# A change to a kernel

A Trainium2 kernel in Tile. Each change is traced through the code before it is run; then its result is given, and at the end why.

## The reference

~~~python
import numpy as np
import jax
import jax.numpy as jnp
def _softmax(x, axis=-1):
    return jax.nn.softmax(x, axis=axis)
def _gelu(x):
    return jax.nn.gelu(x, approximate=True)
def _silu(x):
    return jax.nn.silu(x)
def _sigmoid(x):
    return jax.nn.sigmoid(x)
def _layernorm(x, axis=-1, eps=1e-5):
    m = jnp.mean(x, axis=axis, keepdims=True)
    v = jnp.var(x, axis=axis, keepdims=True)
    return (x - m) / jnp.sqrt(v + eps)
def _scatter_add(tgt, idx, src, axis=0):
    return tgt.at[idx].add(src)
def _segment_sum(src, seg, n):
    return jax.ops.segment_sum(src, seg, n)
kernel_name = 'mk_gnn_preln_d1_gnn_64_194223'
def setup_inputs(seed: int = 0):
    np.random.seed(seed)
    _w = jnp.asarray
    def _rec_inputs():
        import jax
        import jax.numpy as jnp
        _gk = jax.random.key(seed)
        x = -0.000202 + 1 * jax.random.normal(jax.random.fold_in(_gk, 1), (100000, 64), jnp.float32)
        _s = jax.random.randint(jax.random.fold_in(_gk, 2), (1600000,), 0, 100000, jnp.int32)
        _d = jax.random.randint(jax.random.fold_in(_gk, 3), (1600000,), 0, 100000, jnp.int32)
        _loop = jnp.arange(100000, dtype=jnp.int32)
        src = jnp.concatenate([_s, _d, _loop])
        dst = jnp.concatenate([_d, _s, _loop])
        _o = jnp.argsort(dst, stable=True)
        src = src[_o]
        dst = dst[_o]
        return x, src, dst
    x, src, dst = _rec_inputs()
    def _L0_gnn_setup():
        import jax, jax.numpy as jnp
        import numpy as np
        V = 100000
        E = 1600000
        C_IN = 64
        C_OUT = 64
        key = jax.random.key(seed)
        k1, k2, k3, k4, k5 = jax.random.split(key, 5)
        features = jax.random.normal(k1, (V, C_IN), dtype=jnp.float32)
        src = jax.random.randint(k2, (E,), 0, V, dtype=jnp.int32)
        tgt = jnp.sort(jax.random.randint(k3, (E,), 0, V, dtype=jnp.int32))
        W = jax.random.normal(k4, (C_OUT, 2 * C_IN), dtype=jnp.float32) * (1.0 / np.sqrt(2 * C_IN))
        b = jax.random.normal(k5, (C_OUT,), dtype=jnp.float32) * 0.01
        return {'features': features, 'src': src, 'tgt': tgt, 'W': W, 'b': b}
    _L0_gnn_all = _L0_gnn_setup()
    _L0_gnn_in = {k: v for k, v in _L0_gnn_all.items() if k in ('W', 'b', )}
    del _L0_gnn_all
    return {
        "x": x,
        "src": src,
        "dst": dst,
        "L0_gnn_W": _L0_gnn_in["W"],
        "L0_gnn_b": _L0_gnn_in["b"],
    }
def reference(x, src, dst, L0_gnn_W, L0_gnn_b):
    import jax
    import jax.numpy as jnp
    def _L0_gnn_ref(features, src, tgt, W, b):
        import jax, jax.numpy as jnp
        import numpy as np
        V = 100000
        E = 1600000
        C_IN = 64
        C_OUT = 64
        num_v = features.shape[0]
        local = features[tgt]
        nbr = features[src]
        x = jnp.concatenate([local, nbr - local], axis=-1)
        y = jnp.einsum('ec,oc->eo', x, W) + b
        s = jax.ops.segment_sum(y, tgt, num_segments=num_v)
        cnt = jax.ops.segment_sum(jnp.ones((y.shape[0],), y.dtype), tgt, num_segments=num_v)
        cnt = cnt[:, None]
        return jnp.where(cnt > 0, s / jnp.maximum(cnt, 1.0), 0.0)
    h = jnp.maximum(_layernorm(x, axis=-1), 0.0)
    x = x + _L0_gnn_ref(h, src, dst, L0_gnn_W, L0_gnn_b)
    return x
~~~

## The kernel

This version passes the check below. Parts that the changes do not touch are left out, as marked.

~~~python
from contextlib import ExitStack, contextmanager, nullcontext
import numpy as np
import concourse.bacc as bacc
import concourse.bass as bass
import concourse.tile as tile
from concourse import mybir
from concourse._compat import with_exitstack
from concourse.bass import ds
from concourse.bass_utils import run_bass_kernel_spmd
from concourse.masks import make_identity
F32 = mybir.dt.float32
BF16 = mybir.dt.bfloat16
I32 = mybir.dt.int32
I16 = mybir.dt.int16
AF = mybir.ActivationFunctionType
ALU = mybir.AluOpType
AX = mybir.AxisListType
PSUM = bass.MemoryType.PSUM
DRAM = bass.MemoryType.DRAM
POOL = mybir.EngineType.Pool
SP = mybir.EngineType.SP
DVE = mybir.EngineType.DVE
PE = mybir.EngineType.PE
ACT = mybir.EngineType.Activation
P = 128
P = 128
EPS = 1e-5
J = 28
CHUNK = P * J
QUADS = 32, 32
LANES = len(QUADS)
KG = 4
JH = 7
LAG = 3
GATHER = 1150
FILL = 0.055
REST = 4
GAP = 5
DUE = 18
HELD = 3
HOTS = 3
KEPT = 3
JA = 16
W = 4
G = P // W
CH = 256
NT = CH // P
CS = 640
NB = CS // P
NR = 3
REACH = NR * P
SHIFT = CS - REACH
KS = 32
KW = 2 * KS
NO = CH // KS
NX = 2
SLOTS = NX * KS
SPILL = 48
JOIN = 4
BITS = 8
FETCH = 320
PAD = 64
D = 4
BIAS = 0x30000000
END = 0x3A000000
PIECES = 1024, 1024
HEAD = 10
AHEAD = 200
COUNTS = 1
GAIN = 2.0 ** 40
PART = 256
TG = 4
SEG = 32
CUTS = 0, 16, 48, 80, 104, 128
SL = 8
SUB = 8
GP = 4
def f32_of(bits):
    return float(np.array([bits], np.uint32).view(np.float32)[0])
def rows_of(v):
    return -(-(v + 2 * P) // (P * SUB)) * P * SUB
def nodes_per_step(npt):
    return max(t for t in range(4, 29, 4) if npt % t == 0)
def plan(v, e):
    wl = 1 << int(np.log2(33 * CH * 1.05))
    ew = wl - PAD
    nw = sum(QUADS) * W
    return wl, nw, -(-(e - nw * ew) // CHUNK)
@with_exitstack
def gnn_preln(ctx: ExitStack, tc, x, src_w, dst_w, src_p, dst_p, src_a, dst_a, wT, b, out, V, E):
    nc = tc.nc
    R, C = x.shape
    C1 = C + 1
    C3 = 3 * C
    CE = C3 + 1
    CT = C3 + 2
    NPT = R // P
    T = nodes_per_step(NPT)
    NL, _, EW = src_w.shape
    WL = EW + PAD
    BASES = [sum(QUADS[:l]) for l in range(NL)]
    SETS = sum(QUADS)
    NCB = -(-V // CS)
    NE = NCB + 1
    NG = -(-NCB // SL)
    FROM = [*CUTS, NE]
    LEAD = FROM[1]
    NSG = len(FROM) - 1
    KEEP = SEG // TG
    NTB = -(-NCB // TG)
    RT = max(R, NCB * CS)
    NCH = src_p.shape[0]
    NMT = -(-NCH // P)
    NF = src_a.shape[0]
    ASIDE = V + P
    assert NT == 2 and NB == 5 and W * KS == P and 2 * CE + NT <= 512
    assert 2 * C == P and SL % GP == 0 and NCB % GP and max(QUADS) <= G
    assert NCB % JOIN == 1 and SL % JOIN == 0 and SEG % TG == 0
    assert NE - FROM[-2] > 4 * GP and NSG > 1 and NTB - FROM[-2] // TG >= SEG // TG
    assert all(a % SL == 0 and 4 * GP <= z - a <= SEG for a, z in zip(FROM, FROM[1:]))
    consts = ctx.enter_context(tc.tile_pool(name="consts", bufs=1))
    dram = ctx.enter_context(tc.tile_pool(name="dram", bufs=1, space=DRAM))
    hb = dram.tile([R, C], F32, name="hb")
    h3 = dram.tile([RT, CT], BF16, name="h3")
    acc = dram.tile([R, C1], F32, name="acc")
    NBR = -(-(SETS * W + NCH) // P)
    shared = dram.tile([NBR * P, C1], F32, name="shared")
    shared_i = dram.tile([NBR * P, 1], I32, name="shared_i")
    base_f = dram.tile([NMT, P], F32, name="base_f")
    base_i = dram.tile([2, NMT, P], I32, name="base_i")
    wb_d = dram.tile([2, SETS * W, 1], I32, name="wb_d")
    LONG = P * WL + NT * P
    ksort = dram.tile([NL * LONG, 1], I32, name="ksort")
    sr_d = dram.tile([SETS, NCB, 2, P], I16, name="sr_d")
    dt_d = dram.tile([NG, P, SETS, SL * 2 * D], I16, name="dt_d")
    et_d = dram.tile([P, SETS, (NO + NX) * D], I16, name="et_d")
    xs_d = dram.tile([P, SETS, NX], I32, name="xs_d")
    part_d = dram.tile([SETS, P, W, NT * CE], F32, name="part_d")
    tables = dram.tile([NTB, P, TG, NB * CT], BF16, name="tables")
    ident = consts.tile([P, P], F32, name="ident")
    make_identity(nc, ident)
    identb = consts.tile([P, P], BF16, name="identb")
    nc.vector.tensor_copy(identb, ident)
    iota = consts.tile([P, P], F32, name="iota")
    nc.gpsimd.iota(iota, pattern=[[1, P]], base=0, channel_multiplier=0,
                   allow_small_or_imprecise_dtypes=True)
    eps = consts.tile([P, 1], F32, name="eps")
    nc.vector.memset(eps, EPS)
    w_mean = consts.tile([P, 2, C], F32, name="w_mean")
    w_own = consts.tile([P, 2, C], F32, name="w_own")
    nc.vector.memset(w_mean, 0.0)
    nc.vector.memset(w_own, 0.0)
    for i in range(2):
        nc.sync.dma_start(w_own[i * C:i * C + C, i], wT[:C])
        nc.sync.dma_start(w_mean[i * C:i * C + C, i], wT[C:])
    nc.vector.tensor_sub(w_own, w_own, w_mean)
    base_b = consts.tile([P, NMT * P], F32, name="base_b")
    base_r = consts.tile([1, NMT * P], I32, name="base_r")
    pcols = consts.tile([P, NR], F32, name="pcols")
    nc.gpsimd.iota(pcols, pattern=[[P, NR]], base=0, channel_multiplier=1,
                   allow_small_or_imprecise_dtypes=True)
    pcol = pcols[:, 0:1]
    inner = consts.tile([P, 1], F32, name="inner")
    nc.vector.tensor_scalar(inner, pcol, float(P - 1), None, op0=ALU.is_lt)
    wb_r = consts.tile([1, SETS * W], I32, name="wb_r")
    turns = consts.tile([1, 2], I32, name="turns")
    ones = consts.tile([P, 1], F32, name="ones")
    nc.vector.memset(ones, 1.0)
    onesb = consts.tile([P, 1], BF16, name="onesb")
    nc.vector.memset(onesb, 1.0)
    odd = consts.tile([P, 2 + 5 * LANES], F32, name="odd")
    nc.vector.memset(odd, 0.0)
    b_sb = consts.tile([P, C], F32, name="b_sb")
    nc.sync.dma_start(b_sb, b.to_broadcast([P, C]))
    b3 = consts.tile([3 * 32, 2, C], BF16, name="b3")
    nc.vector.memset(b3, 0.0)
    b_part = consts.tile([P, C], BF16, name="b_part")
    for i in range(3):
        nc.vector.tensor_copy(b_part, b_sb)
        nc.vector.tensor_sub(b_sb, b_sb, b_part)
        nc.vector.tensor_copy(b3[32 * i:32 * i + 1], b_part[32 * i:32 * i + 1, None, :].to_broadcast([1, 2, C]))
    ones3 = consts.tile([3 * 32, P], BF16, name="ones3")
    nc.vector.memset(ones3, 1.0)
    x_v = x.rearrange("(p t) c -> p t c", p=P)
    hb_v = hb.rearrange("(p t) c -> p t c", p=P)
    h3_v = h3[:R].rearrange("(p t) c -> p t c", p=P)
    acc_v = acc.rearrange("(p t) c -> p t c", p=P)
    out_v = out.rearrange("(p t) c -> p t c", p=P)
    turns_ps = ctx.enter_context(tc.tile_pool(name="turns_ps", bufs=1, space=PSUM))
    t32 = turns_ps.tile([P, (P + CH) // 2], I32, name="t32")
    turned = {P: t32.bitcast(I16)[:, :P], CH: t32.bitcast(I16)[:, P:]}
    with tc.tile_pool(name="once", bufs=1) as once:
        t16 = once.tile([P, P + CH], I16, name="t16")
# ... lines 194 to 198 left out
    lane_keys = [firsts.enter_context(tc.tile_pool(name="keys0", bufs=1, side="right")).tile([P, WL], F32, name="keys0")]
    def load_keys(l):
        nc.sync.dma_start(lane_keys[l].bitcast(I32)[:, :EW], dst_w[l])
    with tc.tile_pool(name="pre", bufs=2) as pre, tc.tile_pool(name="small", bufs=4) as small, \
            tc.tile_pool(name="pre_ps", bufs=1, space=PSUM) as pre_ps, \
            tc.tile_pool(name="st_ps", bufs=2, space=PSUM) as st_ps:
        xts = {}
        def load_x(t):
            if t < NPT:
                xts[t] = pre.tile([P, T, C], F32, name="xt", bufs=5)
                nc.sync.dma_start(xts[t], x_v[:, t:t + T])
        load_x(0)
        load_x(T)
        zeros = pre.tile([P, T, C1], F32, name="zeros", bufs=1)
# ... lines 213 to 217 left out
        least = small.tile([P, NMT], F32, name="least", bufs=1)
        most = small.tile([P, NMT], F32, name="most", bufs=1)
        nc.vector.memset(least, 0.0)
        nc.vector.memset(most, 0.0)
        def bounds(m):
            n = min(P, NCH - m * P)
            d = pre.tile([P, CHUNK], I32, name="d")
# ... lines 225 to 231 left out
            span = small.tile([P, NMT], F32, name="span", bufs=1)
# ... lines 233 to 235 left out
            l_ps = pre_ps.tile([NMT, 2, P], F32, name="l_ps")
            nc.tensor.transpose(l_ps[:, 0], least, ident)
            nc.tensor.transpose(l_ps[:, 1], most, ident)
            l_f = small.tile([NMT, P], F32, name="l_f", bufs=1)
            nc.vector.tensor_copy(l_f, l_ps[:, 0])
            l_i = small.tile([NMT, 2, P], I32, name="l_i", bufs=1)
# ... lines 242 to 248 left out
        def center(t):
            if t >= NPT:
                return
            load_x(t + 2 * T)
            xt = xts.pop(t)
            st = st_ps.tile([P, 5, T], F32, name="st", bufs=3)
            nc.vector.tensor_reduce(st[:, 0], xt, axis=AX.X, op=ALU.add)
            nc.vector.tensor_scalar_mul(st[:, 1], st[:, 0], 1.0 / C)
            nc.vector.tensor_sub(xt, xt, st[:, 1, :, None].to_broadcast([P, T, C]))
            sq = pre.tile([P, T, C], F32, name="sq", bufs=4)
            nc.scalar.activation(sq, xt, AF.Square)
            begun[t] = xt, st, sq
        center(0)
        for t in range(0, NPT, T):
# ... lines 263 to 268 left out
            parts = pre.tile([P, T, CT], BF16, name="parts", bufs=3)
# ... lines 270 to 281 left out
    with tc.tile_pool(name="few", bufs=1) as few, ExitStack() as early:
        rows = early.enter_context(tc.tile_pool(name="rows", bufs=3))
        index = early.enter_context(tc.tile_pool(name="index", bufs=2))
# ... lines 285 to 287 left out
        def pinned(to):
            traced = nc.cur_bb.bb.instructions
            end = traced[-1]
            yield
            assert nc.cur_bb.bb.instructions is traced
            k = len(traced)
            while traced[k - 1] is not end:
                k -= 1
            for i in traced[k:]:
                if i.engine == to.engine:
                    tc.add_manual_dep(i, to.name, mybir.DependencyInfo(mybir.DependencyClass.NoSync,
                                                                       mybir.DependencyReason.DATA), reason="pinned")
        def after(engine):
            return pinned(last[engine].ins) if engine in last else nullcontext()
        def number(at, engine, most):
            with after(engine):
                return nc.values_load(at, engines=[engine], min_val=0, max_val=most)
        def behind():
            return after(DVE)
        EDGE = P - KS
        def parted(edge, of):
            nc.vector.tensor_copy(edge[EDGE:], of[EDGE:])
            nc.vector.tensor_scalar(of[EDGE:], of[EDGE:], inner[EDGE:], None, op0=ALU.mult)
        def store(base, at, edge, part, n):
            assert cleared
            with after(SP):
                row = nc.values_load(base, engines=[SP], min_val=0, max_val=V)
                last[SP] = nc.sync.dma_start(shared[at], edge)
                nc.sync.dma_start(acc[ds(row + 1, n)].rearrange("(b p) c -> p b c", p=P), part)
# ... lines 317 to 319 left out
        def add_later(due, add):
            later.append((count[0] + due, add))
            later.sort(key=lambda of: of[0])
        def add_now(all_of_them=False):
            while later and cleared and (all_of_them or (later[0][0] <= count[0] and count[0] - count[1] >= GAP)):
                later.pop(0)[1]()
                count[1] = count[0]
        def one_hot(out, numbers, n):
            shape = [out.shape[0], out.shape[1], n // D, D]
            return nc.vector.tensor_tensor(out.rearrange("p k (a d) -> p k a d", d=D),
                                    numbers[:, :, None].to_broadcast(shape),
                                    turned[n].rearrange("p (a d) -> p a d", d=D)[:, None].to_broadcast(shape),
                                    ALU.is_equal)
        def chunks(n):
            def numbers(q):
                k = min(KG, n - q)
                at = slice(q, q + k)
                si = index.tile([P, KG, J], I32, name="si")
                di = index.tile([P, KG, J], I32, name="di", bufs=1)
# ... lines 339 to 342 left out
                rel = index.tile([P, KG, J], F32, name="rel", bufs=1)
                nc.vector.tensor_sub(rel[:, :k], di[:, :k], base_b[:, at][:, :, None].to_broadcast([P, k, J]))
                near = index.tile([P, KG, J, D], I16, name="near")
# ... lines 346 to 348 left out
            def addition(q, sums, edge):
                store(base_r[0:1, q:q + 1], slice(SETS * W + q, SETS * W + q + 1), edge[P - 1:], sums[:, None], P)
# ... lines 351 to 353 left out
            for k in range(n * parts + 1):
                q, part = divmod(k, parts)
                u = q % KG
                if q < n:
                    if u == 0 and part == 0:
                        si, near = ahead
                    hot = rows.tile([P, JH, P], BF16, name="hot", bufs=HOTS)
                    nb = rows.tile([P, JH, CT], BF16, name="nb", bufs=HOTS)
                    with behind():
                        one_hot(hot, near[:, u, part * JH:part * JH + JH], P)
                for j in range(JH):
# ... lines 365 to 370 left out
                    if before is not None and j == HELD:
                        ps = room["ps"].tile([P, 512], F32, name="gp")
                        with after(PE):
                            for i in range(JH):
                                last[PE] = nc.tensor.matmul(ps[:, :CE], lhsT=before[0][:, i], rhs=before[1][:, i, :CE],
                                                            start=i == 0, stop=i == JH - 1)
                        if before[2] == 0:
                            raw = rows.tile([P, parts, CE], F32, name="raw", bufs=2)
                        nc.scalar.copy(raw[:, before[2]], ps[:, :CE])
                        if before[2] == parts - 1:
                            done = before[3], raw
                    if done is not None and (j == HELD - 1 or j == JH - 1 and q == n):
                        sums = rows.tile([P, C1], F32, name="sums", bufs=LAG + 2)
                        edge = rows.tile([P, C1], F32, name="edge", bufs=LAG + 2)
# ... lines 385 to 392 left out
                    if q < n:
                        add_now()
                        yield True
                if u == KG - 2 and part == parts - 1 and q + 2 < n:
                    with behind():
                        ahead = numbers(q + 2)
                if q < n:
                    before = (hot, nb, part, q)
        def drain(events):
            for _ in events:
                pass
        def sort_lane(l, keys, piece, few, ps):
            PIECE = PIECES[l]
            whole = keys.bitcast(I32)
            wb = piece.tile([P, 4], F32, name="wb")
# ... lines 408 to 413 left out
            wb_i = piece.tile([P, 2], I32, name="wb_i")
            nc.vector.tensor_copy(wb_i, wb[:, 0:2])
            mine = slice(BASES[l] * W, (BASES[l] + QUADS[l]) * W)
            for x in range(2):
                for i in range(W):
                    nc.sync.dma_start(wb_d[x, mine].rearrange("(g i) o -> i g o", i=W)[i],
                                      wb_i[i * G:i * G + QUADS[l], x:x + 1])
            nc.sync.dma_start(wb_r[:, mine], wb_d[0, mine].rearrange("w o -> o w"))
            nc.sync.dma_start(shared_i[mine], wb_d[0, mine])
            scratch = piece.tile([P, 6, PART], I32, name="scratch", bufs=1)
# ... lines 424 to 439 left out
            def compare():
                if held:
                    lo, hi, tmp, _ = held.pop()
                    nc.vector.tensor_tensor(lo, tmp, hi, ALU.min)
                    last[DVE] = nc.vector.tensor_tensor(hi, tmp, hi, ALU.max)
            def exchange(lo, hi, tmp, *of):
                if held and any(a < y and x < z for a, z in of for x, y in held[0][3]):
                    compare()
                last[ACT] = nc.scalar.copy(tmp, lo)
                compare()
                held.append((lo, hi, tmp, of))
            def merge(p, k):
                def blocks(b, q, m):
                    r = keys[:, 2 * p * b:2 * p * (b + q)].rearrange("p (b l) -> p b l", l=2 * p)
                    if k < p:
                        r = r[:, :, k:2 * p - k]
                    r = r.rearrange("p b (m s t) -> p b m s t", s=2, t=k)
                    tmp = ps.tile([P, PIECE], F32, name="tmp")
                    exchange(r[:, :, :, 0], r[:, :, :, 1],
                             tmp[:, :q * m * k].rearrange("p (b m t) -> p b m t", b=q, t=k),
                             (2 * p * b, 2 * p * (b + q)))
                def run(a, n):
                    tmp = ps.tile([P, PIECE], F32, name="tmp")
                    exchange(keys[:, a:a + n], keys[:, a + k:a + k + n], tmp[:, :n],
                             (a, a + n), (a + k, a + k + n))
                def groups(a, n):
                    r = keys[:, a:a + 2 * k * n].rearrange("p (m s t) -> p m s t", s=2, t=k)
                    tmp = ps.tile([P, PIECE], F32, name="tmp")
                    exchange(r[:, :, 0], r[:, :, 1], tmp[:, :n * k].rearrange("p (m t) -> p m t", t=k),
                             (a, a + 2 * k * n))
# ... lines 470 to 500 left out
            pos = piece.tile([P, NCB + 2], F32, name="pos", bufs=1)
            nc.vector.memset(pos[:, 0:1], 0.0)
            nc.vector.memset(pos[:, NCB + 1:], float(EW))
            junk = piece.tile([P, 2, wide], BF16, name="junk", bufs=1)
            bound_i = piece.tile([P, NCB + 1], I32, name="bound_i", bufs=1)
            nc.gpsimd.iota(bound_i, pattern=[[CS, NCB + 1]], base=0, channel_multiplier=0)
            nc.vector.tensor_scalar(bound_i, bound_i, 10, BIAS, op0=ALU.logical_shift_left, op1=ALU.bitwise_or)
            bound = piece.tile([P, NCB + 1], F32, name="bound", bufs=1)
            nc.vector.tensor_scalar_mul(bound, bound_i.bitcast(F32), GAIN)
            nth = 0
            def around(c):
                r = next(r for a, z, r in spans if a <= c < z)
                a = min(max(c // 2 * two + c % 2 * (two // 2) - r, 0), WL - 2 * r)
                return slice(a, a + 2 * r)
            def count_next():
                nonlocal nth
                nth += 1
                at = around(nth)
                nc.scalar.activation(junk[:, 0, :at.stop - at.start], keys[:, at], AF.Sign, bias=bound[:, nth:nth + 1],
                                     scale=-GAIN, accum_out=pos[:, nth:nth + 1])
# ... lines 521 to 536 left out
            for t in range(len(tail) + 2 * regions):
                for i in range(regions):
                    q = t - 2 * i
                    if 0 <= q < len(tail):
                        if i < len(tail[q]):
                            part, n = tail[q][i]
                            part()
                            due = min(due + n * COUNTS / PIECE, 4.0)
                            while due >= 1.0 and nth < NCB and around(nth + 1).stop <= ready:
                                count_next()
                                due -= 1.0
                            yield 2.083 * n + 290
                        if q == len(tail) - 1:
# ... lines 550 to 552 left out
                            if a < WL:
                                nc.sync.dma_start(
                                    ksort[l * LONG:l * LONG + P * WL].rearrange("(w l) o -> w (l o)", w=P)[:, a:ready],
                                    keys[:, a:ready].bitcast(I32))
            assert ready == WL and not held
            end = piece.tile([NT, P], F32, name="end", bufs=1)
            nc.vector.memset(end, f32_of(END))
# ... lines 560 to 589 left out
            sizes = piece.tile([P, NCB + 1], F32, name="sizes", bufs=1)
            nc.vector.tensor_sub(sizes, pos[:, 1:], pos[:, :NCB + 1])
            nc.vector.tensor_scalar(flags[:, 3:4], sizes[:, NCB:], float(CH), None, op0=ALU.is_gt)
            size = few.tile([P, NCB], F32, name="size", bufs=LANES)
            nc.vector.tensor_copy(size, sizes[:, :NCB])
            row = few.tile([P, 1], F32, name="row", bufs=LANES)
            nc.gpsimd.iota(row, pattern=[[0, 1]], base=l * LONG, channel_multiplier=WL,
                           allow_small_or_imprecise_dtypes=True)
            at_i = few.tile([P, NCB + NO // 2], I32, name="at_i", bufs=LANES)
# ... lines 599 to 604 left out
        def fill_lane(l, piece, took):
            at_i, row, size = slots[l]
            flags = odd[:, 1 + 5 * l:6 + 5 * l]
            ng = QUADS[l]
            mine = slice(BASES[l], BASES[l] + ng)
            lost = piece.tile([P, NCB], F32, name="lost", bufs=1)
            high = piece.tile([P, NCB], F32, name="high", bufs=1)
            first = piece.tile([P, NCB], I32, name="first", bufs=1)
            nc.gpsimd.iota(first, pattern=[[CS, NCB]], base=BIAS >> 10, channel_multiplier=0)
            off = piece.tile([P, NG * SL], I32, name="off", bufs=1)
# ... lines 615 to 620 left out
            def apart_keys(k, kf):
                m = min(SL, NCB - k * SL)
                n = m // JOIN
                bits = piece.tile([P, BITS, SL], I32, name="bits", bufs=1)
# ... lines 625 to 627 left out
                moved = piece.tile([P, SL // JOIN, JOIN - 1, FETCH], I32, name="moved", bufs=1)
# ... lines 629 to 642 left out
                keys = piece.tile([P, SL, KW], I32, name="keys", bufs=1)
# ... lines 644 to 650 left out
            def fetch(k):
                fetched[k] = kf = piece.tile([P, SL // JOIN, FETCH], I32, name="kf", bufs=2)
                starts = range(k * SL, min(k * SL + SL, NCB), JOIN) if k < NG else [NCB]
                for h, c in enumerate(starts):
                    last[POOL] = nc.gpsimd.indirect_dma_start(
                        out=kf[:, h, :NO * KS if k == NG else FETCH if c + JOIN <= NCB else KW], out_offset=None, in_=ksort,
                        in_offset=bass.IndirectOffsetOnAxis(ap=at_i[:, c:c + 1], axis=0))
                    took()
                    yield
            def spread(numbers, n, to):
                t16 = piece.tile([P, 2 * SL * KS], I16, name="t16", bufs=2)
                nc.vector.transpose(t16[:, :n * KS], numbers)
                t4 = piece.tile([P, G, 2 * SL, D], I16, name="t4", bufs=1)
                nc.scalar.copy(t4[:, :, :n], t16[:, :n * KS].rearrange("p (c g) -> p g c", g=G)[:, :, :, None]
                               .to_broadcast([P, G, n, D]))
                nc.sync.dma_start(to.rearrange("p g (c d) -> p g c d", d=D), t4[:, :ng, :n])
            yield from fetch(0)
            for k in range(NG):
# ... lines 669 to 673 left out
                sr = piece.tile([P, SL, KW], I32, name="sr", bufs=1)[:, :m]
                nc.vector.tensor_scalar(sr, kf, 10, None, op0=ALU.logical_shift_right)
                nc.vector.tensor_tensor(sr, sr, first[:, c0:c0 + m, None].to_broadcast([P, m, KW]), ALU.subtract)
                far = piece.tile([P, SL, KS], I32, name="far", bufs=1)[:, :m]
# ... lines 678 to 683 left out
                s16 = piece.tile([P, SL, KW], I16, name="s16", bufs=2)[:, :m]
# ... lines 685 to 692 left out
                k16 = piece.tile([P, SL * KW], I16, name="k16", bufs=2)
# ... lines 694 to 700 left out
            o16 = piece.tile([P, NO * KS], I16, name="o16", bufs=1)
            nc.vector.tensor_scalar(o16.rearrange("p (c s) -> p c s", s=KW), kf, float(2 * CS), -1.0, op0=ALU.min, op1=ALU.max)
            spread(o16, NO, et_d[:, mine, :NO * D])
            fit = piece.tile([P, NCB, 2], F32, name="fit", bufs=1)
            more = piece.tile([P, NCB, 2], F32, name="more", bufs=1)
            room = piece.tile([P, NCB], F32, name="room", bufs=1)
# ... lines 707 to 714 left out
            over = piece.tile([P, 2 * NCB], F32, name="over", bufs=1)
            nc.vector.tensor_tensor_scan(over, ones.to_broadcast([P, 2 * NCB]), more, 0.0, op0=ALU.mult, op1=ALU.add)
            nc.vector.tensor_scalar(flags[:, 4:5], over[:, 2 * NCB - 1:], float(SPILL), None, op0=ALU.is_gt)
            xno = piece.tile([P, SLOTS], F32, name="xno", bufs=1)
# ... lines 719 to 721 left out
            xpos = piece.tile([P, SLOTS], F32, name="xpos", bufs=1)
# ... lines 723 to 730 left out
            xin = piece.tile([P, SLOTS], F32, name="xin", bufs=1)
            nc.vector.tensor_scalar(xin, xno, -1.0, 1.0, op0=ALU.mult, op1=ALU.add)
            nc.vector.tensor_mul(xpos, xpos, xin)
            xat = piece.tile([P, SLOTS], I32, name="xat", bufs=1)
            nc.vector.tensor_copy(xat, xpos)
            kx = piece.tile([P, SLOTS], I32, name="kx", bufs=1)
# ... lines 737 to 743 left out
            xs = piece.tile([P, SLOTS], I32, name="xs", bufs=1)
            nc.vector.tensor_scalar(xs, kx, 10, None, op0=ALU.logical_shift_right)
            nc.vector.tensor_scalar(xs, xs, float(-(BIAS >> 10)), float(V), op0=ALU.add, op1=ALU.min)
            xT = piece.tile([P, SLOTS], I32, name="xT", bufs=1)
            nc.vector.transpose(xT, xs)
            xg = piece.tile([P, G, NX], I32, name="xg", bufs=1)
# ... lines 750 to 752 left out
            x16 = piece.tile([P, SLOTS], I16, name="x16", bufs=1)
# ... lines 754 to 757 left out
        def quads():
# ... lines 759 to 762 left out
            groups = [(l, x, BASES[l] + u, range(s, min(s + GP, FROM[x + 1])))
                      for l in range(NL) for x in range(NSG) for u in range(QUADS[l])
                      for s in range(FROM[x], FROM[x + 1], GP)]
            def load_table(k, engine):
                m = min(TG, NCB - k * TG)
                tabs[k % KEEP] = tab = stay.tile([P, TG, NB, CT], BF16, name=f"tab{k % KEEP}")
                engine.dma_start(tab[:, :m].rearrange("p c b f -> p (c b f)"),
                                 tables[k][:, :m].rearrange("p c x -> p (c x)"))
            step = 0
            def load_sources(g):
# ... lines 773 to 779 left out
                if s % SL == 0:
                    m = min(SL, NCB - s)
                    srs[q, s // SL] = sr = load.tile([P, SL, 2, P], I16, name="srs", bufs=2)
# ... lines 783 to 785 left out
            def begin(g):
# ... lines 787 to 791 left out
                if s % SL == 0:
                    m = min(SL, NCB - s)
                    dts[q, s // SL] = dt = load.tile([P, SL, 2, D], I16, name="dt")
# ... lines 795 to 797 left out
                if x and k == 3 * GP:
                    prevs[q] = load.tile([P, W, NT * CE], F32, name="prev", bufs=1)
# ... lines 800 to 802 left out
                if k == 0:
                    if q == BASES[l]:
                        spilled[l] = load.tile([P, G, NX], I32, name="xs", bufs=2)
                        with after(SP):
                            last[SP] = nc.sync.dma_start(spilled[l][:, :QUADS[l]].rearrange("p o r -> p (o r)"),
                                                         xs_d[:, q:q + QUADS[l]].rearrange("p o r -> p (o r)"))
                    xs = spilled[l][:, q - BASES[l]]
                    et = load.tile([P, NO + NX, D], I16, name="et", bufs=2)
                    nc.sync.dma_start(et.rearrange("p i d -> p (i d)"), et_d[:, q:q + 1].rearrange("p o i -> p (o i)"))
                    rows_x = load.tile([P, NX, CT], BF16, name="rows_x", bufs=2)
# ... lines 813 to 819 left out
                if k == 4 * GP:
                    owns[q] = load.tile([P, W, NT, CT], BF16, name="own", bufs=1)
# ... lines 822 to 825 left out
            def one_hots(g):
# ... lines 827 to 831 left out
                if c == 0:
                    n = min(SL, NCB - s)
                    gh = hots.tile([P, NR, SL, 2, P], BF16, name="gh", bufs=2)
# ... lines 835 to 841 left out
                dh = hots.tile([P, GP, 2, CH], BF16, name="dh")
# ... lines 843 to 846 left out
                if s + m == NCB:
                    eh = hots.tile([P, GP, 2, CH], BF16, name="dh")
# ... lines 849 to 853 left out
            def picks(g):
# ... lines 855 to 857 left out
                for s in of:
                    if s == NCB:
                        continue
                    gp = g_ps.tile([P, 512], F32, name="gp")
                    gp = gp[:, :2 * CE].rearrange("p (i c) -> p i c", i=2)
                    gs[q, s] = hots.tile([P, 2, CE], BF16, name="gs", bufs=2 * GP)
# ... lines 864 to 870 left out
                    last[ACT] = nc.scalar.copy(gs[q, s], gp)
                    if q == BASES[l] + QUADS[l] - 1 and (s % TG == TG - 1 or s == NCB - 1):
                        k = s // TG + KEEP if x < NSG - 1 else s // TG % KEEP
                        if k < NTB and (l, x) != (NL - 1, NSG - 1):
                            load_table(k, nc.scalar)
                    yield x
            def apart(hot, of, to, **flags):
                for b in range(NT):
                    for i in range(W):
                        at = slice(i * KS, i * KS + KS)
                        nc.tensor.matmul(total[:, i, to(b)], lhsT=hot[at, b * P:b * P + P], rhs=of[at],
                                         start=flags.get("start", False) and b == 0, stop=flags.get("stop", False),
                                         skip_group_check=True)
            def put(x, q, s):
                nonlocal total
                final = x == NSG - 1
                if s == FROM[x] and q in BASES:
                    total = a_ps.tile([P, W, 512], F32, name="total")
                if s < NCB:
                    for i in range(2):
                        apart(dhots[q, s][:, i], gs[q, s][:, i],
                              lambda b: slice(b * CE, b * CE + CE), start=s == FROM[x] and i == 0,
                              stop=not final and s == FROM[x + 1] - 1 and i == 1)
                    if final or s < FROM[x + 1] - 1:
                        return
# ... lines 896 to 901 left out
            def clear():
                while clearing:
                    x, q = clearing.pop()
                    final = x == NSG - 1
                    whole = load.tile([P, W, NT * CE + NT], F32, name="whole", bufs=1)
# ... lines 907 to 920 left out
            def keep(q, whole):
                nc.sync.dma_start(part_d[q], whole[:, :, :NT * CE])
            def close(q, whole):
                sums = load.tile([P, W, NT, C1], F32, name="wsums", bufs=2)
                for i in range(W):
                    for b in range(NT):
                        part = whole[:, i, b * CE:b * CE + CE]
                        nc.vector.scalar_tensor_tensor(part, owns[q][:, i, b, :CE], whole[:, i, NT * CE + b:NT * CE + b + 1],
                                                       part, op0=ALU.mult, op1=ALU.add)
                    both = whole[:, i, :NT * CE].rearrange("p (b c) -> p b c", b=NT)
                    nc.vector.tensor_reduce(sums[:, i, :, :C], both[:, :, :C3].rearrange("p b (s c) -> p b c s", s=3),
                                            axis=AX.X, op=ALU.add)
                nc.vector.tensor_copy(sums[:, :, :, C:],
                                      whole[:, :, :NT * CE].rearrange("p w (b c) -> p w b c", b=NT)[:, :, :, C3:])
                edge = load.tile([P, W, C1], F32, name="wedge", bufs=2)
                parted(edge, sums[:, :, NT - 1])
                for i in range(W):
                    def addition(w=q * W + i, i=i):
                        if w < SETS * W - 1:
                            store(wb_r[0:1, w:w + 1], slice(w, w + 1), edge[P - 1:, i], sums[:, i], CH)
                            return
                        nc.sync.dma_start(shared[w:w + 1], edge[P - 1:, i])
                        at = number(wb_r[0:1, w:w + 1], POOL, V)
                        nc.gpsimd.dma_start(acc[ds(at + 1, CH)].rearrange("(b p) c -> p b c", p=P), sums[:, i],
                                            accum_op=ALU.add)
                    add_later(DUE, addition)
            for k in range(KEEP):
                load_table(k, nc.sync)
            load_sources(0)
            begin(0)
            begin(1)
            one_hots(0)
            drain(picks(0))
            for g in range(len(groups)):
                begin(g + 2)
                one_hots(g + 1)
                clear()
                for x in picks(g + 1):
                    yield x
                    count[0] += 1
                    step += 1
                    while closing and closing[0][0] <= step:
                        close(*closing.pop(0)[1:])
                    while keeping and keeping[0][0] <= step:
                        keep(*keeping.pop(0)[1:])
                    add_now()
                _, x, q, of = groups[g]
                for s in of:
                    put(x, q, s)
            clear()
            for of in closing:
                close(*of[1:])
        slots = {}
        filled = [0] * NL
        ev = chunks(NCH)
        owed = 0.0
        made = 0
        def gathers(more):
            nonlocal owed, made
            owed += more
            while owed >= 1.0:
                if next(ev, None):
                    made += 1
                owed -= 1.0
        def took():
            nonlocal owed
            owed -= 1.0
        def own_part(pool, own_ps):
            zeros = pool.tile([P, T, C1], F32, name="zeros", bufs=1)
            nc.gpsimd.memset(zeros, 0.0)
            yield
            for t in range(0, NPT, T):
                nc.scalar.dma_start(acc_v[:, t:t + T], zeros)
                yield
            cleared.append(True)
            hts = {}
            def load_h(t):
                if t < NPT:
                    hts[t] = pool.tile([P, T, CT], BF16, name="ht")
                    nc.sync.dma_start(hts[t], h3_v[:, t:t + T])
            def turn(t, u):
                t_ps = own_ps.tile([P, SUB // 2, P], F32, name="t_ps")
                for i in range(min(SUB, T - u) // 2):
                    for a in range(2):
                        for k in range(3):
                            nc.tensor.matmul(t_ps[a * C:a * C + C, i], lhsT=hts[t][:, u + 2 * i + a, k * C:k * C + C],
                                             rhs=identb, start=k == 0, stop=k == 2)
                return t_ps
            load_h(0)
            load_h(T)
            yield
            parts = [(t, u) for t in range(0, NPT, T) for u in range(0, T, SUB)]
            t_ps = turn(*parts[0])
            yield
            for at, (t, u) in enumerate(parts):
                n = min(SUB, T - u)
                if u == 0:
                    own = pool.tile([P, T, C], F32, name="own")
                hT = pool.tile([P, SUB // 2, P], F32, name="hT")
                nc.scalar.copy(hT[:, :n // 2], t_ps[:, :n // 2])
                o_ps = own_ps.tile([P, SUB, C], F32, name="o_ps")
                o2 = o_ps.rearrange("p (i a) c -> p i (a c)", a=2)
                for i in range(n // 2):
                    nc.tensor.matmul(o2[:, i], lhsT=ones3, rhs=b3.rearrange("p a c -> p (a c)"), start=True, stop=False)
                    nc.tensor.matmul(o2[:, i], lhsT=hT[:, i], rhs=w_own.rearrange("p a c -> p (a c)"),
                                     start=False, stop=True)
                yield
                nc.scalar.copy(own[:, u:u + n], o_ps[:, :n])
                if u + n == T:
                    nc.sync.dma_start(hb_v[:, t:t + T], own)
                    del hts[t]
                    load_h(t + 2 * T)
                if at + 1 < len(parts):
                    t_ps = turn(*parts[at + 1])
                yield
        def background():
            for l in range(NL):
                with tc.tile_pool(name="fill", bufs=2, side="right") as fill:
                    yield from fill_lane(l, fill, took)
        with tc.tile_pool(name="keys", bufs=1) as big, tc.tile_pool(name="piece", bufs=2) as piece, \
                tc.tile_pool(name="sort_ps", bufs=2, space=PSUM) as ps, tc.tile_pool(name="rows_ps", bufs=1, space=PSUM) as rows_ps, \
                tc.tile_pool(name="own", bufs=2) as own, tc.tile_pool(name="own_ps", bufs=1, space=PSUM) as own_ps:
            room["ps"] = rows_ps
            owns = own_part(own, own_ps)
            for l in range(1, NL):
                lane_keys.append(big.tile([P, WL], F32, name=f"keys{l}"))
            i = 0
            for l in range(NL):
                for ns in sort_lane(l, lane_keys[l], piece, few, ps):
                    if i == AHEAD and l + 1 < NL:
                        load_keys(l + 1)
                    k = i - 40
                    if 0 <= k < NCB:
                        with pinned(last[ACT].ins):
                            nc.scalar.dma_start(tables[k // TG, :, k % TG].rearrange("p (b f) -> p b f", b=NB),
                                                h3[k * CS:(k + 1) * CS].rearrange("(b p) f -> p b f", b=NB))
                    if i >= HEAD and i % 2:
                        next(owns, None)
                    gathers(ns / GATHER)
                    i += 1
            drain(owns)
        firsts.close()
        with tc.tile_pool(name="load", bufs=3) as load, tc.tile_pool(name="hots", bufs=3) as hots, \
                tc.tile_pool(name="g_ps", bufs=3, space=PSUM) as g_ps, \
                tc.tile_pool(name="a_ps", bufs=1, space=PSUM) as a_ps, tc.tile_pool(name="stay", bufs=1) as stay:
            room["ps"] = g_ps
            rest = background()
            while filled[0] < LEAD // SL:
                next(rest)
                gathers(0.5)
            spent = 0.0
            fetches = NL * (NG * SL // JOIN + 1 + SPILL)
            pace = (NCH * J - made + fetches) / (SETS * NCB)
            for x in quads():
                gathers(pace)
                spent += FILL
                while spent >= 1.0:
                    spent -= 1.0
                    with pinned(last["hots"].ins):
                        next(rest, None)
            assert next(rest, None) is None
            drain(ev)
            add_now(True)
    with tc.tile_pool(name="few", bufs=1) as few, tc.tile_pool(name="w_ps", bufs=1, space=PSUM) as wps:
        row = few.tile([1, 3, max(SETS * W, NCH)], F32, name="row")
        wb_m = few.tile([1, SETS * W], I32, name="wb_m")
        nc.sync.dma_start(wb_m, wb_d[1].rearrange("w o -> o w"))
        base_m = few.tile([1, NMT * P], I32, name="base_m")
        nc.sync.dma_start(base_m, base_i[1].rearrange("m p -> (m p)")[None, :])
        for k, (r, m, n) in enumerate(((wb_r, wb_m, SETS * W), (base_r, base_m, NCH))):
            nc.vector.tensor_scalar_add(row[:, 0, :n - 1], r[:, :n - 1], 1.0)
            nc.vector.tensor_tensor(row[:, 0, :n - 1], row[:, 0, :n - 1], m[:, :n - 1], ALU.max)
            nc.vector.tensor_copy(row[:, 1, :n - 1], r[:, 1:n])
            nc.vector.tensor_tensor(row[:, 0, :n - 1], row[:, 1, :n - 1], row[:, 0, :n - 1], ALU.is_lt)
            nc.vector.tensor_scalar(row[:, 1, :n - 1], row[:, 1, :n - 1], float(V), None, op0=ALU.is_lt)
            nc.vector.tensor_mul(row[:, 0, :n - 1], row[:, 0, :n - 1], row[:, 1, :n - 1])
            nc.vector.tensor_reduce(row[:, 2, k:k + 1], row[:, 0, :n - 1], axis=AX.X, op=ALU.max)
        nc.vector.tensor_copy(row[:, 0, 0:1], base_r[:, 0:1])
        nc.vector.tensor_scalar_add(row[:, 1, 0:1], wb_r[:, SETS * W - 2:SETS * W - 1], float(CH))
        nc.vector.tensor_tensor(row[:, 1, 0:1], row[:, 1, 0:1], wb_m[:, SETS * W - 1:], ALU.max)
        nc.vector.tensor_tensor(row[:, 2, 2:3], row[:, 0, 0:1], row[:, 1, 0:1], ALU.is_lt)
        nc.vector.tensor_reduce(odd[0:1, 1 + 5 * LANES:], row[:, 2, 0:3], axis=AX.X, op=ALU.max)
        for q in range(NBR):
            n = min(P, SETS * W + NCH - q * P)
            at = few.tile([P, 1], I32, name="at", bufs=NBR)
            nc.sync.dma_start(at[:n], shared_i[q * P:q * P + n])
            some = few.tile([P, C1], F32, name="some", bufs=NBR)
            nc.scalar.dma_start(some[:n], shared[q * P:q * P + n])
            nc.gpsimd.indirect_dma_start(
                out=acc, out_offset=bass.IndirectOffsetOnAxis(ap=at[:n, 0:1], axis=0),
                in_=some[:n], in_offset=None, compute_op=ALU.add)
        worst = few.tile([P, 1], F32, name="worst")
        nc.vector.tensor_reduce(worst, odd, axis=AX.X, op=ALU.max)
        w_ps = wps.tile([1, P], F32, name="w_ps")
        nc.tensor.transpose(w_ps, worst, ident)
        w_all = few.tile([1, 1], F32, name="w_all")
        nc.vector.tensor_reduce(w_all, w_ps, axis=AX.X, op=ALU.max)
        nc.vector.tensor_copy(turns[:, 0:1], w_all)
        nc.vector.tensor_scalar_mul(turns[:, 1:2], w_all, float(NF))
    n_clear = nc.values_load(turns[0:1, 0:1], min_val=0, max_val=1)
    n_slow = nc.values_load(turns[0:1, 1:2], min_val=0, max_val=NF)
    with tc.tile_pool(name="clear", bufs=1) as one:
        zeros = one.tile([P, T, C1], F32, name="zeros")
        nc.vector.memset(zeros, 0.0)
        with tc.For_i(0, n_clear, 1):
            for t in range(0, NPT, T):
                nc.scalar.dma_start(acc_v[:, t:t + T], zeros)
    with tc.tile_pool(name="any", bufs=2) as edge, tc.tile_pool(name="any_c", bufs=1) as one, \
            tc.tile_pool(name="any_ps", bufs=4, space=PSUM) as edge_ps:
        aside = one.tile([P, 1], F32, name="aside")
        nc.vector.tensor_scalar_add(aside, pcol, float(ASIDE))
        before = one.tile([P, P], F32, name="before")
        nc.vector.tensor_scalar(before, iota, pcol, None, op0=ALU.is_lt)
        with tc.For_i(0, n_slow, 1) as c:
            si = edge.tile([P, JA], I32, name="si")
            nc.sync.dma_start(si, src_a[ds(c, 1)].rearrange("o p j -> p (o j)"))
            di = edge.tile([P, JA], I32, name="di")
            nc.sync.dma_start(di, dst_a[ds(c, 1)].rearrange("o p j -> p (o j)"))
            dr = edge.tile([P, P, JA], I32, name="dr")
            nc.scalar.dma_start(dr.rearrange("q p j -> q (p j)"),
                                dst_a[ds(c, 1)].rearrange("o p j -> o (p j)").to_broadcast([P, P * JA]))
            nb = edge.tile([P, JA, CT], BF16, name="nb")
            for j in range(JA):
                nc.gpsimd.indirect_dma_start(
                    out=nb[:, j], out_offset=None, in_=h3,
                    in_offset=bass.IndirectOffsetOnAxis(ap=si[:, j:j + 1], axis=0))
            same = edge.tile([P, JA, P], BF16, name="same")
            nc.vector.tensor_tensor(same, dr.rearrange("q p j -> q j p"),
                                    di[:, :, None].to_broadcast([P, JA, P]), ALU.is_equal)
            prior = edge.tile([P, JA, P], F32, name="prior")
            nc.vector.tensor_mul(prior, same, before[:, None, :].to_broadcast([P, JA, P]))
            first = edge.tile([P, JA], F32, name="first")
            nc.vector.tensor_reduce(first, prior, axis=AX.X, op=ALU.add)
            nc.vector.tensor_scalar(first, first, 0.0, None, op0=ALU.is_equal)
            to = edge.tile([P, JA], F32, name="to")
            nc.vector.tensor_scalar(to, di, aside, None, op0=ALU.subtract)
            nc.vector.tensor_mul(to, to, first)
            ti = edge.tile([P, JA], I32, name="ti")
            nc.vector.tensor_scalar(ti, to, aside, None, op0=ALU.add)
            for j in range(JA):
                ps = edge_ps.tile([P, CE], F32, name="ps")
                nc.tensor.matmul(ps, lhsT=same[:, j], rhs=nb[:, j, :CE], start=True, stop=True)
                sums = edge.tile([P, C1], F32, name="sums", bufs=4)
                nc.vector.tensor_reduce(sums[:, :C], ps[:, :C3].rearrange("p (s c) -> p c s", s=3), axis=AX.X, op=ALU.add)
                nc.scalar.copy(sums[:, C:], ps[:, C3:])
                nc.gpsimd.indirect_dma_start(
                    out=acc, out_offset=bass.IndirectOffsetOnAxis(ap=ti[:, j:j + 1], axis=0),
                    in_=sums, in_offset=None, compute_op=ALU.add)
    with tc.tile_pool(name="post", bufs=2) as post, tc.tile_pool(name="post_ps", bufs=2, space=PSUM) as post_ps:
        loads = {}
        def load_all(t):
            if t < NPT:
                loads[t] = tuple(post.tile([P, T, w], F32, name=name, bufs=3) for name, w in (("at", C1), ("ht", C), ("xo", C)))
                for tile_, of in zip(loads[t], (acc_v, hb_v, x_v)):
                    nc.sync.dma_start(tile_, of[:, t:t + T])
        load_all(0)
        load_all(T)
        for t in range(0, NPT, T):
            load_all(t + 2 * T)
            at, ht, xo = loads.pop(t)
            cnt = post_ps.tile([P, 2, T], F32, name="cnt", bufs=2)
            nc.vector.tensor_scalar_max(cnt[:, 0], at[:, :, C], 1.0)
            nc.vector.reciprocal(cnt[:, 1], cnt[:, 0])
            mean = post.tile([P, T, C], F32, name="mean")
            nc.vector.tensor_mul(mean, at[:, :, :C], cnt[:, 1, :, None].to_broadcast([P, T, C]))
            some = post.tile([P, T], F32, name="some")
# ... lines 1187 to 1189 left out
            yt = post.tile([P, T, C], F32, name="yt")
            for u in range(0, T, SUB):
                n = min(SUB, T - u)
                c_ps = post_ps.tile([P, SUB // 2, P], F32, name="c_ps")
                for i in range(n // 2):
                    nc.tensor.transpose(c_ps[:, i], mean[:, u + 2 * i:u + 2 * i + 2].rearrange("p a c -> p (a c)"), ident)
                catT = post.tile([P, SUB // 2, P], F32, name="catT", bufs=3)
                nc.scalar.copy(catT[:, :n // 2], c_ps[:, :n // 2])
                y_ps = post_ps.tile([P, SUB, C], F32, name="y_ps")
# ... lines 1199 to 1203 left out
def kernel(x, src, dst, L0_gnn_W, L0_gnn_b):
    x, src, dst = np.asarray(x), np.asarray(src), np.asarray(dst)
    V, C = x.shape
    E = src.shape[0]
    R = rows_of(V)
# ... lines 1209 to 1211 left out
    def padded(a, n, fill):
        whole = np.full((n, *a.shape[1:]), fill, a.dtype)
        whole[:len(a)] = a
        return whole
    def by_lane(a):
        lanes = np.split(a.reshape(sum(QUADS), W, ew), np.cumsum(QUADS)[:-1])
        lanes = [np.concatenate([q, np.repeat(q[-1:], G - len(q), axis=0)]) for q in lanes]
        return np.ascontiguousarray(np.stack(lanes).transpose(0, 2, 1, 3)).reshape(LANES, P, ew)
# ... lines 1220 to 1232 left out
    ins = [nc.dram_tensor(f"in_{n}", a.shape, mybir.dt.from_np(a.dtype), kind="ExternalInput").ap()
           for n, a in arrays.items()]
    out = nc.dram_tensor("out", (R, C), F32, kind="ExternalOutput").ap()
# ... lines 1236 to 1240 left out
~~~

## The check

Each version is built for the chip and then run in the instruction-level simulator with its race detector on. The run must end, and the outputs must be finite and agree with the reference within bounds. A version can fail by a data race, a semaphore race, a deadlock, NaN or inf, wrong values, a read of memory that it has not written, or a refusal by the build. The simulator fills memory that was never written with NaN and refuses most reads of bytes that still belong to an earlier tile. Tile gives a tile its slot at its first write; tiles of one tag take their slots in the order in which the code first writes them, while other ready work may be reordered; a deadlock over slots is found when the kernel is built. The race detector takes semaphore waits and drains, with what follows from them, as order. Queue order serves between TensorE's matmuls and transposes, except in the row-tile case below; on another engine it does not order a compute instruction's write after an earlier compute instruction's read, whatever the distance. It also counts as data races, when nothing orders them, two engines on one PSUM bank and 32-partition quadrant, reads included; two matmuls from different row tiles of one tiling mode into one bank and quadrant; and two Pool instructions in which different Q7 cores both read or both write the same 16 partitions, the cores being counted from each operand's start partition. A wait on an engine's compute instruction covers its earlier compute instructions. Most reads of SBUF or PSUM bytes last written under another tensor's name are refused, padding included.

## Change 1, to the kernel above

~~~diff
--- before.py
+++ after.py
@@ -27,7 +27,7 @@
 EPS = 1e-5
 J = 28
 CHUNK = P * J
-QUADS = 32, 32
+QUADS = 32, 32, 27
 LANES = len(QUADS)
 KG = 4
 JH = 7
@@ -63,7 +63,7 @@
 D = 4
 BIAS = 0x30000000
 END = 0x3A000000
-PIECES = 1024, 1024
+PIECES = 1024, 1024, 1024
 HEAD = 10
 AHEAD = 200
 COUNTS = 1
~~~

### Trace

1. The diff, in order.
- `QUADS = 32, 32, 27`: `LANES` and `NL` become 3, `SETS` 91, `BASES` [0, 32, 64]. It touches `nw`, `NCH`, `NMT`, `NBR`, the DRAM tiles sized by `SETS`, the `LANES` slots in `few`, the `odd` columns, `lane_keys`, and every loop over lanes.
- `PIECES = 1024, 1024, 1024`: a third entry for `PIECES[l]`; it touches tag `tmp` in `sort_ps`.

2. Shapes. With e = 3,300,000 and v = 100,000: `wl` = 8192 and `ew` = 8128. `nw` goes from 256 to 364. The remainder is 3,300,000 − 364·8128 = 341,408, so `NCH` = 96 (was 341), `NMT` = 1, `NBR` = ceil(460/128) = 4. `max(QUADS) <= G` holds with 32. `odd` has 2 + 15 = 17 columns; lane 2 takes `odd[:, 11:16]` and the last column is 16. That closes.

3. Does a 27-set lane break the layout? `by_lane` fills it with `np.repeat(q[-1:], G - len(q), axis=0)` to 32 sets, and the stores cut it again: `wb_i[i * G:i * G + QUADS[l], x:x + 1]` and `t4[:, :ng, :n]`. `mine` for lane 2 is 256..364 in `wb_d`, with 27 rows per i. Closed by those lines.

4. PSUM in the sort phase: `tmp` is 4 KiB, two banks, twice, so 4; `rows_ps` 1, `own_ps` 2, `t32` 1. The sum is 8, as before, since the third piece is also 1024.

5. SBUF in the sort phase grows by one `keys` tile, 32,768 bytes per partition. The printed parts are about: consts 5.6 KB, `few` 4 KB, `rows` 22.6 KB, `index` 3.6 KB, keys0 32.8 KB, keys1 and keys2 65.5 KB, `own` 47.4 KB, `piece` 9.3 KB without `junk`. That is near 191 KB. The Trainium skill's SBUF page leaves about 208 KiB (213 KB) usable. `wide` is left out, so the total cannot be completed; the printed part fits.

6. Who writes the new tile `keys2` before lane 2 sorts it? It is made by `lane_keys.append(big.tile([P, WL], F32, name=f"keys{l}"))` for l = 1, 2. Its data can come only through `load_keys(l)`, which does `nc.sync.dma_start(lane_keys[l].bitcast(I32)[:, :EW], dst_w[l])`. The printed call for later lanes is `if i == AHEAD and l + 1 < NL: load_keys(l + 1)`, with AHEAD = 200.

7. The counter by hand. `i = 0` stands before `for l in range(NL):`, and `i += 1` is in the inner loop; nothing resets it between lanes. So i equals 200 exactly once. In which lane? In the passing version NL = 2, and `l + 1 < NL` holds only for l = 0, so lane 1 gets its keys there only if i = 200 falls in lane 0. Lane 0's piece size and sort are unchanged, so it still does: that trip calls `load_keys(1)`. In lane 1, i is already above 200 on its first trip, so `load_keys(2)` is never called. In lane 2 the guard 3 < 3 is false as well.

8. Could a left-out line load lane 2? The lines before the `keys` pool come before `lane_keys[2]` exists, so `load_keys(2)` cannot run there. Parts of `sort_lane` are left out; it receives `keys` as an argument, and the printed caller loads lane 1 in advance, which would be pointless if the sorter loaded its own keys. No printed line writes keys2[:, :EW] before the sort.

9. Consequence. `sort_lane(2, lane_keys[2], ...)` views `whole = keys.bitcast(I32)`, fills `wb` from lines left out, and then runs exchanges such as `nc.scalar.copy(tmp, lo)` over the columns. The bytes of keys2 were never written under that name; they are fresh or lie where tiles of the closed `pre` pools were. Either way the first read is of unwritten memory or of another tile's data. That precedes any output comparison.

10. Remaining places. Table reloads use `(l, x) != (NL - 1, NSG - 1)` and `BASES[l] + QUADS[l] - 1`, so lane 1 reloads tables 0..7 for lane 2. `xs` with two buffers serves lane 2 after lane 0 is finished. `chunks` with n = 96 stops fetching at q = 94, since 96 < 96 is false. These hold. Whether `rest` is exhausted under `FILL` rests on hidden yields.

11. Weighing: the missing load of lane 2's keys is certain on every schedule and is met during the sort, before any pacing assertion could matter at run time. A build refusal over the unwritten tile or over space, or NaN reported first, is the lesser possibility. The forecast is a read of memory never written or still another tile's.

Verdict before the run: it reads memory that it has not written, or goes out of bounds (chance of passing: 4 in 100).

### Result

The version read memory that it had not written, or went out of bounds.

~~~text
RuntimeError: Attempt to read data for sbuf tensor keys2_749 (id: 119) accessed memory that's potentially conflicting with
  - sq_659 (line 258, id: 111)
  - sq_676 (line 258, id: 113)
  - parts_682 (line 269, id: 114)
  - parts_699 (line 269, id: 116)
  - parts_710 (line 269, id: 117)
~~~

## Trying a fix

Steps 7 to 9 found this: `keys2_749` has no load, so its first read meets bytes last held by `sq_659`, `parts_682` and three others. The repair has to supply one `load_keys(l + 1)` per lane, so the test counts trips within the lane instead of using the running `i`.

~~~diff
--- before.py
+++ after.py
@@ -1047,6 +1047,6 @@
             i = 0
             for l in range(NL):
-                for ns in sort_lane(l, lane_keys[l], piece, few, ps):
-                    if i == AHEAD and l + 1 < NL:
+                for trip, ns in enumerate(sort_lane(l, lane_keys[l], piece, few, ps)):
+                    if trip == AHEAD and l + 1 < NL:
                         load_keys(l + 1)
                     k = i - 40
~~~

In lane 0 `trip` equals `i`, so `load_keys(1)` stays where it was. Lane 1 has the same piece size and should also pass 200 trips, which calls `load_keys(2)` before lane 2 begins. The build already accepted the space and the pacing assertion, and no tile is added. What remains is a second fault in the 27-set lane or in the tables of 96 chunks, hidden until now because the run stopped early. Chance of passing: 80 in 100.

The patched version passed the check.

The pass confirms that lane 1 makes more than 200 trips and that the per-lane `trip` gets `keys2` loaded in time; no second fault showed. The patched version was not run on a chip. The patch cures the fault and gives up nothing of the change: all three lanes stay, and the load of `keys2` is issued in the course of lane 1's sort. Calling `load_keys(l + 1)` before each lane's trips would be another place; it was not run.

## Why change 1 failed

The deciding rule is the kernel's own Python control flow: `i = 0` stands before the lane loop and nothing resets it, so `i == AHEAD` holds once in the whole sort phase. Two lanes protected the old kernel, because one later lane needs one load.

A chip would be harmed too: it would sort leftover bytes instead of the lane's edges. Whether the `odd` flags would divert such a run to the fallback loop was not run.

The trace in hindsight. The forecast was right, and step 7 decided it. The sizes recount correctly: 341,408 edges remain, `NCH` 96, `NBR` 4, eight PSUM banks, and the printed SBUF parts near 191 KB. Step 11 is imprecise in "before any pacing assertion could matter at run time": `assert next(rest, None) is None` is plain Python run while the kernel is built, so its failure would have come before any simulated read. Step 10 left that outcome open; since the message concerns a read, the assertion held for this version. Step 8 inferred that the left-out lines of `sort_lane` load no keys, and the message supports that. Step 5's incomplete space sum is settled as fitting, since the version was built and run. The patched version also passed on values, which bears out step 3 on the 27-set lane.

To carry over. When a change raises a loop's trip count, check every one-shot trigger of the form `counter == constant` inside it, and where that counter is reset. Here the prefetch fired once for two lanes, and a third lane needed a second firing.
